# A change to a kernel

A Trainium2 kernel in Tile for eight cores. Each change is traced through the code before it is run; then its result is given, and at the end why.

## The inputs

From the reference program:

~~~python
kernel_name = 'mk_recurrent_d1_jaxref_r4_c8fdad'
~~~

The reference program's inputs, by name, type and shape, before any split over the cores:

~~~text
L0_attn_x: bfloat16 [4, 1024, 256]
L0_attn_w_qkv: bfloat16 [768, 256]
L0_attn_w_out: bfloat16 [256, 256]
L0_ffn_wqkv: bfloat16 [2, 256, 1536]
L0_ffn_q_scale: bfloat16 [2, 64]
L0_ffn_k_scale: bfloat16 [2, 64]
L0_ffn_wo: bfloat16 [2, 512, 256]
L0_ffn_ln_g: bfloat16 [2, 256]
L0_ffn_ln_b: bfloat16 [2, 256]
L0_ffn_w1: bfloat16 [2, 256, 1364]
L0_ffn_b1: bfloat16 [2, 1364]
L0_ffn_w2: bfloat16 [2, 682, 256]
L0_ffn_b2: bfloat16 [2, 256]
~~~

## The kernel

This version passes the check below.

~~~python
import numpy as np
import ml_dtypes
from concourse import mybir
import concourse.bass as bass
from contextlib import ExitStack
BF = mybir.dt.bfloat16
F32 = mybir.dt.float32
H16 = mybir.dt.float16
A = mybir.AluOpType
F = mybir.ActivationFunctionType
HID = 682
NEG = -1e20
CH = [(0, 128), (128, 128), (256, 128), (384, 128), (512, 128), (640, 42)]
def input_shard_spec():
    return {"L0_attn_x": (("core_a", "core_b"), None, None)}
def _pack(c, dt):
    off, o, parts = {}, 0, []
    for k, v in c.items():
        off[k] = (o, v.shape[1])
        parts.append(v)
        o += v.shape[1]
    return np.concatenate(parts, 1).astype(dt), off
def _consts():
    p = np.arange(128)
    col = np.arange(128)
    c = {"ident": np.eye(128)}
    perm = np.zeros((128, 256))
    for sw in range(2):
        for hh in range(2):
            for cc in range(4):
                for s in range(2):
                    for f in range(8):
                        perm[hh * 64 + cc * 16 + s * 8 + f, sw * 128 + hh * 64 + (s ^ sw) * 32 + cc * 8 + f] = 1.0
    c["perm"] = perm
    c["rep"] = (p[:, None] == col[None, :] % 32) * 1.0
    for qk in range(2):
        for hg in range(2):
            c[f"ssq{qk}{hg}"] = (col[None, :] // 8 == 8 * qk + 4 * hg + p[:, None] // 32) * 1.0
            c[f"bc{qk}{hg}"] = (p[:, None] == 8 * (8 * qk + 4 * hg + col[None, :] // 32)) * 1.0
    early = c
    c = {}
    for k in range(4):
        g = np.zeros((128, 135))
        b = np.zeros((128, 128))
        w = np.zeros((128, 128))
        for cc in range(4):
            g[32 * cc + 16, 8 * (4 * k + cc) + 7] = 1.0
            b[8 * (4 * k + cc):8 * (4 * k + cc) + 8, 32 * cc:32 * cc + 16] = 1.0
            hl = (cc % 2) * 4 + 2 * (k % 2) + cc // 2
            for d in range(16):
                w[hl * 16 + d, 32 * cc + d] = 1.0
        c[f"gden{k}"] = g
        c[f"gbc{k}"] = b
        if k < 2:
            c[f"wpad{k}"] = w
    for kd in range(2):
        m = np.full((128, 256), -1.0 / 256)
        m[p, kd * 128 + p] += 1.0
        c[f"cen{kd}"] = m
    c["oct"] = (p[:, None] % 8 == np.arange(256)[None, :] // 32) * 1.0
    c["ones256"] = np.full((128, 128), 1.0 / 256)
    late = c
    t = np.arange(-128, 512)
    f = p % 32
    inv = 1.0 / 10000.0 ** (2.0 * f / 64)
    ang = t[None, :] * inv[:, None]
    base = (2.0 * f + 0.4 * 64) / (1.4 * 64)
    sc = base[:, None] ** ((t[None, :] - 192) / 64.0)
    tl = {"lqc": (8.0 * np.cos(ang) * sc)[:, 128:], "lqs": (8.0 * np.sin(ang) * sc)[:, 128:],
          "lkc": np.cos(ang) / sc, "lks": np.sin(ang) / sc}
    f8 = p % 8
    inv8 = 1.0 / 10000.0 ** (f8 / 8.0)
    sg = np.where((p // 32) % 2 == 1, 1.0, -1.0)
    def tab(t):
        ang = t[None, :] * inv8[:, None]
        return [np.cos(ang), sg[:, None] * np.sin(ang)]
    gtab, sm = [], []
    for h in range(2):
        gtab.append(np.concatenate(tab(np.arange(512)) + tab(np.arange(-512, 0) if h else np.arange(512, 1024)), 1))
        gm = (((p % 32) // 8)[:, None] == np.arange(4)[None, :]) * 1.0
        one = lambda v: np.full((128, 1), v)
        sm.append(np.concatenate([one(float(h)), gm, one(1e-5), one(-30.0), one(15 * np.log(2.0)), one(-15.0),
                                  one(15 * np.log(2.0) + np.log(16.0)), one(0.0), np.zeros((128, 5))], 1))
    bf = ml_dtypes.bfloat16
    j, i = p[:, None], col[None, :]
    prev, own = np.where(i <= j, 0.0, NEG), np.where(i >= j, 0.0, NEG)
    none = np.full((128, 128), NEG)
    safe = {"mask": np.concatenate([prev, own, prev, own], 1), "maskq": np.concatenate([prev.T, own.T], 1)}
    sh = [np.concatenate([prev if h else none, own, prev, own, prev.T if h else none, own.T], 1) for h in range(2)]
    return (_pack(safe, bf), np.concatenate(sh, 0).astype(bf), _pack(early, bf), _pack(late, bf), _pack(tl, np.float16), np.concatenate(gtab, 0).astype(np.float16),
            np.concatenate(sm, 0).astype(np.float32))
def kernel(tc, ins, outs):
    nc = tc.nc
    class Ordered:
        def __init__(self, eng):
            self.eng = eng
        def __getattr__(self, name):
            f = getattr(self.eng, name)
            def call(*a, **k):
                r = f(*a, **k)
                tc.keep_in_program_order(r)
                return r
            return call
    V, S, G, T = Ordered(nc.vector), Ordered(nc.scalar), Ordered(nc.gpsimd), Ordered(nc.tensor)
    (safe_c, soff), safe_h, (early, eoff), (late, loff), (tl, toff), gtab, sm = _consts()
    safe_d = nc.inline_tensor(safe_c, name="csafe")
    safeh_d = nc.inline_tensor(safe_h, name="csafeh")
    early_d = nc.inline_tensor(early, name="cearly")
    late_d = nc.inline_tensor(late, name="clate")
    tl_d = nc.inline_tensor(tl, name="ctab")
    gt_d = nc.inline_tensor(gtab, name="cgtab")
    sm_d = nc.inline_tensor(sm, name="csmall")
    x = ins["L0_attn_x"][0]
    out = outs[0].rearrange("b l d -> (b l) d")
    groups = [list(range(8))]
    pid = nc.partition_id()
    half = pid % 2
    vpid = nc.vector.partition_id()
    slot = (vpid // 2) * 2
    def run(safe, flag):
        es = ExitStack()
        sb = es.enter_context(tc.sbuf_pool(name="sb", bufs=1))
        wk = es.enter_context(tc.sbuf_pool(name="wk", bufs=2)); w0 = es.enter_context(tc.sbuf_pool(name="w0", bufs=1))
        pp = es.enter_context(tc.sbuf_pool(name="pp", bufs=4))
        p4 = es.enter_context(tc.sbuf_pool(name="p4", bufs=4))
        gk = es.enter_context(tc.sbuf_pool(name="gk", bufs=1 if safe else 2))
        pS = es.enter_context(tc.psum_pool(name="pS", bufs=2))
        pA = es.enter_context(tc.psum_pool(name="pA", bufs=1))
        pM = es.enter_context(tc.psum_pool(name="pM", bufs=3))
        def mm(name="mm", shape=(128, 512), dt=F32):
            return pM.tile(list(shape), dt, name=name, tag="mm")
        S.preload_act_table_set("natural_log_exp_and_others")
        es.enter_context(nc.allow_non_contiguous_dma("tiny parameter vectors"))
        ld = nc.sync.dma_start
        xt = sb.tile([128, 8, 256], BF, name="xt")
        ld(out=xt[:, 4:8, :], in_=x[bass.ds(half * 512, 512), :].rearrange("(a p) d -> p a d", p=128))
        ld(out=xt[:, 0:4, :], in_=x[bass.ds(512 - half * 512, 512), :].rearrange("(a p) d -> p a d", p=128))
        sm_t = sb.tile([128, 16], F32, name="smt")
        ld(out=sm_t[:], in_=sm_d[bass.ds(half * 128, 128), :])
        ce = sb.tile([128, early.shape[1]], BF, name="ce")
        ld(out=ce[:], in_=early_d[:, :])
        wqkv, wvl, wo, w1, w2 = [], [], [], [], []
        def load_qkv(l):
            t = p4.tile([128, 2, 1024], BF, name=f"wqkr{l}", tag="k4")
            ld(out=t[:], in_=ins["L0_ffn_wqkv"][l].rearrange("(k p) e -> p k e", p=128)[:, :, 0:1024])
            wqkv.append(t)
            t = sb.tile([128, 2, 512], BF, name=f"wv{l}")
            ld(out=t[:], in_=ins["L0_ffn_wqkv"][l].rearrange("(k p) e -> p k e", p=128)[:, :, 1024:1536])
            wvl.append(t)
        def load_ffn(l):
            t = sb.tile([128, 4, 256], BF, name=f"wo{l}")
            ld(out=t[:], in_=ins["L0_ffn_wo"][l].rearrange("(k p) e -> p k e", p=128))
            wo.append(t)
            t = sb.tile([128, 2, 2 * HID], BF, name=f"w1{l}")
            ld(out=t[:], in_=ins["L0_ffn_w1"][l].rearrange("(k p) e -> p k e", p=128))
            w1.append(t)
            t = sb.tile([128, 6, 256], BF, name=f"w2{l}")
            ld(out=t[:, 0:5, :], in_=ins["L0_ffn_w2"][l][0:640].rearrange("(k p) e -> p k e", p=128))
            ld(out=t[0:42, 5, :], in_=ins["L0_ffn_w2"][l][640:682])
            w2.append(t)
        load_qkv(0)
        qs32 = sb.tile([32, 2, 2, 2], BF, name="qs32")
        ld(out=qs32[:, 0], in_=ins["L0_ffn_q_scale"].rearrange("l (s f) -> f l s", f=32))
        ld(out=qs32[:, 1], in_=ins["L0_ffn_k_scale"].rearrange("l (s f) -> f l s", f=32))
        ct = sb.tile([128, tl.shape[1]], H16, name="ct")
        ld(out=ct[:], in_=tl_d[:, :])
        wg = ins["L0_attn_w_qkv"]
        wst = p4.tile([128, 6, 256], BF, name="wst", tag="k4")
        ld(out=wst[:], in_=wg.rearrange("(a p) d -> p a d", p=128))
        gt_t = sb.tile([128, 2048], H16, name="gtt", tag="gs")
        ld(out=gt_t[:], in_=gt_d[bass.ds(half * 128, 128), :])
        cl_t = sb.tile([128, late.shape[1]], BF, name="clt")
        ld(out=cl_t[:], in_=late_d[:, :])
        load_ffn(0)
        lgb = sb.tile([128, 2, 2, 2], BF, name="lgb")
        ld(out=lgb[:, 0], in_=ins["L0_ffn_ln_g"].rearrange("l (k p) -> p l k", p=128))
        ld(out=lgb[:, 1], in_=ins["L0_ffn_ln_b"].rearrange("l (k p) -> p l k", p=128))
        b1t = sb.tile([128, 4, 6], BF, name="b1t")
        b1v = ins["L0_ffn_b1"].rearrange("l (a h) -> (l a) h", a=2)
        for a in range(4):
            ld(out=b1t[:, a, 0:5], in_=b1v[a, 0:640].rearrange("(k p) -> p k", p=128))
        ld(out=b1t[0:42, :, 5], in_=b1v[:, 640:682].rearrange("a p -> p a"))
        b2t = sb.tile([128, 2, 2], BF, name="b2t")
        ld(out=b2t[:], in_=ins["L0_ffn_b2"].rearrange("l (k p) -> p l k", p=128))
        load_qkv(1)
        load_ffn(1)
        wos = sb.tile([128, 2, 256], BF, name="wos")
        ld(out=wos[:], in_=ins["L0_attn_w_out"].rearrange("(a p) d -> p a d", p=128))
        b2r = sb.tile([1, 256], BF, name="b2r")
        ld(out=b2r[:], in_=ins["L0_ffn_b2"][1:2, :])
        hflag = sm_t[:, 0:1]
        czero = sm_t[:, 10:11]
        eps, cg, cln, cl, clk = (sm_t[:, k:k + 1] for k in (5, 6, 7, 8, 9))
        if safe:
            sc_t = sb.tile([128, safe_c.shape[1]], BF, name="sct")
            ld(out=sc_t[:], in_=safe_d[:, :])
            sh_t = sb.tile([128, 768], BF, name="sht")
            ld(out=sh_t[:], in_=safeh_d[bass.ds(half * 128, 128), :])
        def C(n):
            for tt, of in ((ce, eoff), (cl_t, loff), (ct, toff)) + (((sc_t, soff),) if safe else ()):
                if n in of:
                    o, w = of[n]
                    return tt[:, o:o + w]
        ident = C("ident")
        wqkp = []
        def permute_qk(l, engs):
            t = sb.tile([128, 2, 2, 4, 128], BF, name=f"wqkp{l}", tag="wqkp")
            for qk in range(2):
                for kd in range(2):
                    for s in range(2):
                        engs[qk].tensor_copy(t[:, kd, qk].rearrange("p (hg s) (c f) -> p s hg c f", s=2, f=32)[:, s],
                                             wqkv[l][:, kd, qk * 512:qk * 512 + 512].rearrange("p (hg c s f) -> p s hg c f", c=4, s=2, f=32)[:, s])
            wqkp.append(t)
        def warm(n):
            t = mm("warm")
            for _ in range(n):
                T.matmul(t[:], ident, ce[:, 0:512], start=True, stop=True)
        def ecopy(eng, out_, in_):
            if eng is S:
                S.activation(out_, in_, F.Copy)
            else:
                eng.tensor_copy(out_, in_)
        st = sb.tile([128, 8, 6], F32, name="st")
        mv = sb.tile([128, 8, 2], F32, name="mv")
        rs = sb.tile([128, 8], F32, name="rs")
        xn = p4.tile([128, 8, 256], H16, name="xn", tag="k4")
        xnT = sb.tile([128, 2, 1024], H16, name="xnT", tag="xg")
        identh = sb.tile([128, 128], H16, name="identh")
        vt = sb.tile([128, 5, 8, 66], H16, name="vt")
        gV = sb.tile([128, 8, 16, 32], H16, name="gV")
        G.memset(vt[:, 1:5, :, 64:66], 1.0)
        G.tensor_copy(vt[:, 0, :, 64:66], hflag.unsqueeze(1).to_broadcast([128, 8, 2]))
        XF0 = sb.tile([128, 2, 642], H16, name="XF0", tag="XF")
        def norm_stats(hb):
            for a in range(4 * hb, 4 * hb + 4):
                V.bn_stats(st[:, a, :], xt[:, a, :])
                V.bn_aggr(mv[:, a, :], st[:, a, :])
            sl = slice(4 * hb, 4 * hb + 4)
            S.activation(rs[:, sl], mv[:, sl, 1], F.Ln, bias=eps)
            S.activation(rs[:, sl], rs[:, sl], F.Exp, scale=-0.5)
        def norm_apply(hb):
            for a in range(4 * hb, 4 * hb + 4):
                V.tensor_scalar(out=xn[:, a, :], in0=xt[:, a, :], scalar1=mv[:, a, 0:1], scalar2=rs[:, a:a + 1],
                                op0=A.subtract, op1=A.mult)
        def norm_turn(hb):
            for kd in range(2):
                pt = mm("xtp", (128, 512), H16)
                for a in range(4):
                    T.transpose(pt[:, a * 128:a * 128 + 128], xn[:, 4 * hb + a, kd * 128:kd * 128 + 128], identh[:])
                if hb:
                    V.tensor_copy(XF0[:, kd, 129:641], pt[:])
                else:
                    V.tensor_scalar(out=XF0[:, kd, 0:129], in0=pt[:, 383:512], scalar1=hflag, scalar2=None, op0=A.mult)
                S.activation(xnT[:, kd, 512 * hb:512 * hb + 512], pt[:], F.Copy)
        warm(10)
        V.tensor_copy(identh[:], ident)
        norm_stats(1)
        norm_apply(1)
        permute_qk(0, (G, V))
        norm_turn(1)
        norm_stats(0)
        rp = mm("repp", (128, 8))
        T.matmul(rp[:], C("rep")[0:32], qs32[:].rearrange("p a b c -> p (a b c)"), start=True, stop=True)
        qskf = sb.tile([128, 2, 2, 2], F32, name="qskf")
        V.tensor_copy(qskf[:].rearrange("p a b c -> p (a b c)"), rp[:])
        qskn = sb.tile([128, 2, 2, 2], F32, name="qskn")
        V.tensor_scalar(out=qskn[:], in0=qskf[:], scalar1=-1.0, scalar2=None, op0=A.mult)
        tabs_l = {}
        def prep(l, qk):
            cn, sn, w_ = (("lqc", "lqs", 512), ("lkc", "lks", 640))[qk]
            tb = sb.tile([128, 4, w_], H16, name=f"tab{l}{qk}", tag=f"tab{qk}")
            s1, s2, n2 = qskf[:, qk, l, 0:1], qskf[:, qk, l, 1:2], qskn[:, qk, l, 1:2]
            for k, (src, sc) in enumerate(((cn, s1), (cn, s2), (sn, s1), (sn, n2))):
                V.tensor_scalar(out=tb[:, k, :], in0=C(src), scalar1=sc, scalar2=None, op0=A.mult)
            tabs_l[l, qk] = tb
        lgf = sb.tile([128, 2, 2, 2], F32, name="lgf")
        b2f = sb.tile([128, 2, 2], F32, name="b2f")
        b1f = sb.tile([128, 4, 6], F32, name="b1f")
        def small():
            G.tensor_copy(lgf[:], lgb[:])
            G.tensor_copy(b2f[:], b2t[:])
            G.tensor_copy(b1f[:, :, 0:5], b1t[:, :, 0:5])
            G.tensor_copy(b1f[0:42, :, 5:6], b1t[0:42, :, 5:6])
        def exchange(src, n, name):
            ev = p4.tile([128, 8, n], H16, name=f"ev{name}", tag="k4") if n > 64 else sb.tile([128, 8, n], H16, name=f"ev{name}")
            with tc.collective(replica_groups=groups, shared_outs=[ev[:]], sems=1) as cc:
                (recv,) = cc.sems
                cc.remote_dma_broadcast_einops(ev[:], src, remote_sem=recv, repeat="R p f -> S p R f")
                cc.wait_inc(recv, 16, acquire=[ev[:]])
            return ev
        gQ = sb.tile([128, 2, 4, 512], H16, name="gQ")
        gK = sb.tile([128, 2, 1024], H16, name="gK")
        wqT = sb.tile([128, 2, 2, 2, 2, 128], BF, name="wqT")
        wvT = sb.tile([128, 2, 256], BF, name="wvT")
        def gproj(th, ch, qk):
            tabs = [gt_t[:, (2 * (1 - th) + k) * 512:(2 * (1 - th) + k) * 512 + 512] for k in range(2)]
            eng = G if qk and not ch and not th else V
            ts = []
            for sw in range(2):
                p = mm("gp2")
                for kd in range(2):
                    T.matmul(p[:], wqT[:, kd, qk, ch, sw, :], xnT[:, kd, 512 * th:512 * th + 512], start=(kd == 0), stop=(kd == 1))
                r = gk.tile([128, 512], H16, name=f"gr{sw}")
                ecopy(S, r[:], p[:])
                t = gk.tile([128, 512], H16, name=f"gt{sw}")
                eng.tensor_tensor(out=t[:], in0=r[:], in1=tabs[sw], op=A.mult)
                ts.append(t)
            if qk:
                eng.tensor_tensor(out=gK[:, ch, 512 * th:512 * th + 512], in0=ts[0][:], in1=ts[1][:], op=A.add)
            else:
                t = gk.tile([128, 512], H16, name="gq", tag="gr0")
                V.tensor_tensor(out=t[:], in0=ts[0][:], in1=ts[1][:], op=A.add)
                def masks(cs, eng):
                    for c in cs:
                        eng.tensor_scalar(out=gQ[:, ch, c, :], in0=t[:], scalar1=sm_t[:, 1 + c:2 + c], scalar2=None, op0=A.mult)
                masks((0, 1) if ch == 0 else range(4), G)
                return lambda: masks((2, 3), V)
        def gval(a):
            p = mm("gv")
            for b in range(2):
                for kd in range(2):
                    T.matmul(p[:, b * 256:b * 256 + 256], xnT[:, kd, (a + b) * 128:(a + b) * 128 + 128], wvT[:, kd, :], start=(kd == 0), stop=(kd == 1))
            ecopy(S, gV[:, a:a + 2, :, 0:16], p[:].rearrange("p (b h d) -> p b h d", b=2, d=16))
        def wq_prep(kd):
            for qk in (1, 0):
                pt = mm("wqp")
                for ch in range(2):
                    T.matmul(pt[:, ch * 256:ch * 256 + 256], wst[:, 2 * qk + ch, kd * 128:kd * 128 + 128], C("perm"), start=True, stop=True)
                ecopy(S, wqT[:, kd, qk].rearrange("p a b c -> p (a b c)"), pt[:])
            pt = mm("wvp", (128, 256), BF)
            for a in range(2):
                T.transpose(pt[:, a * 128:a * 128 + 128], wst[:, 4 + a, kd * 128:kd * 128 + 128], ident)
            ecopy(S, wvT[:, kd, :], pt[:])
        late_w = sb.tile([128, 1536], BF, name="late_w")
        woN = late_w[:, 0:512].rearrange("p (a b) -> p a b", a=2)
        woT = late_w[:, 512:1536].rearrange("p (a b) -> p a b", a=4)
        gOn = sb.tile([128, 4, 512], H16, name="gOn")
        dens = sb.tile([128, 128], F32, name="dens")
        def wo_turn():
            pt = mm("woT", (128, 2, 256), BF)
            for ch in range(2):
                for a in range(2):
                    T.transpose(pt[:, ch, a * 128:a * 128 + 128], wos[:, a, ch * 128:ch * 128 + 128], ident)
            V.tensor_copy(woN, pt[:])
        def wo_spread():
            for ch in range(2):
                pt = mm("woP")
                for g in range(2):
                    T.matmul(pt[:, g * 256:g * 256 + 256], C(f"wpad{g}"), woN[:, ch, :], start=True, stop=True)
                V.tensor_copy(woT[:, 2 * ch:2 * ch + 2, :].rearrange("p a b -> p (a b)"), pt[:])
        if safe:
            nident = sb.tile([128, 16], BF, name="nident")
            V.tensor_scalar(out=nident[:], in0=ident[:, 0:16], scalar1=-1.0, scalar2=None, op0=A.mult)
        def transpose_max(mx, n):
            mT = (sb if n == 16 else w0).tile([128, 512], BF, name=f"mT{n}")
            V.memset(mT[:], 0.0)
            p = mm("mTp", (n, 512), BF)
            for b in range(4):
                T.transpose(p[:, b * 128:b * 128 + 128], mx[:, b, :], ident)
            V.tensor_copy(mT[0:n], p[:])
            return mT
        def pick(h):
            return nident[:, h:h + 1].to_broadcast([128, 128])
        def global_max():
            bg(len(pieces))
            mx = w0.tile([128, 4, 16], BF, name="gmx")
            for ch in range(2):
                for hh in range(2):
                    rows = slice(64 * hh, 64 * hh + 64)
                    for c in range(4):
                        for b in range(4):
                            p = pS.tile([128, 2, 512], F32, name="gmp", tag="S")
                            for k in range(2):
                                T.matmul(p[:, k, :], gQ[rows, ch, c, b * 128:b * 128 + 128], gK[rows, ch, 512 * k:512 * k + 512], start=True, stop=True)
                            h = ch * 8 + hh * 4 + c
                            V.tensor_reduce(out=mx[:, b, h:h + 1], in_=p[:].rearrange("p a b -> p (a b)"), op=A.max, axis=mybir.AxisListType.X)
            return transpose_max(mx, 16)
        def gstream():
            units = [(qh, g, m) for qh in range(2) for g in range(4) for m in (4, 5, 6, 7, 0, 1, 2, 3)]
            avs, done, posts = {}, [], []
            def post_a(qh, g, gO):
                dn = mm("gdn", (128, 32))
                for j in range(8):
                    T.matmul(dn[:], C(f"gden{g}")[:, 7 - j:135 - j], gO[:, 32 * j:32 * j + 32], start=(j == 0), stop=(j == 7))
                r = slice(32 * g, 32 * g + 32)
                rd = dens[r, 32 * qh:32 * qh + 32]
                V.reciprocal(rd, dn[r])
                grb = gk.tile([128, 8, 32], BF, name="grb")
                V.tensor_tensor(out=grb[r], in0=C("oct").rearrange("p (j t) -> p j t", j=8)[r], in1=rd.unsqueeze(1).to_broadcast([32, 8, 32]), op=A.mult)
                posts.append(lambda: post_b(qh, g, gO, grb))
            def post_b(qh, g, gO, grb):
                r = slice(32 * g, 32 * g + 32)
                bp = mm("gbp", (128, 256))
                T.matmul(bp[:], C(f"gbc{g}")[r], grb[r].rearrange("p j t -> p (j t)"), start=True, stop=True, tile_position=(32 * g, 0))
                V.tensor_tensor(out=gOn[:, g, 256 * qh:256 * qh + 256], in0=gO[:], in1=bp[:], op=A.mult)
            def finish(k):
                for _ in range(k):
                    (qh, g, m), P = done.pop(0)
                    if m == 4:
                        avs[qh, g] = pA.tile([128, 256], F32, name="gav", tag="gav")
                    av = avs[qh, g]
                    for pos in range(4):
                        cc, hh = pos // 2, pos % 2
                        head = (g // 2) * 8 + hh * 4 + 2 * (g % 2) + cc
                        T.matmul(av[32 * pos:32 * pos + 32, :], gV[:, m, head, :], P[:, hh, cc, :], start=(m == 4), stop=(m == 3), tile_position=(0, 32 * pos))
                    if m == 3:
                        gO = gk.tile([128, 256], BF, name="gO")
                        V.tensor_copy(gO[:], av[:])
                        posts.append(lambda qh=qh, g=g, gO=gO: post_a(qh, g, gO))
            gmT = global_max() if safe else None
            for n, (qh, g, m) in enumerate(units):
                ch = g // 2
                sps = pS.tile([128, 2, 2, 256], F32, name="gSp", tag="S")
                for cc in range(2):
                    for hh in range(2):
                        rows = slice(64 * hh, 64 * hh + 64)
                        T.matmul(sps[:, hh, cc, :], gK[rows, ch, m * 128:m * 128 + 128], gQ[rows, ch, 2 * (g % 2) + cc, 256 * qh:256 * qh + 256], start=True, stop=not safe)
                        if safe:
                            T.matmul(sps[:, hh, cc, :], pick(ch * 8 + hh * 4 + 2 * (g % 2) + cc), gmT[:, 256 * qh:256 * qh + 256], start=False, stop=True)
                P = pp.tile([128, 2, 2, 256], BF, name="gP", tag="gP")
                S.activation(P[:], sps[:], F.Exp, scale=0.25, bias=czero if safe else cg)
                done.append(((qh, g, m), P))
                if n % 2:
                    if posts:
                        posts.pop(0)()
                    if n > 1:
                        finish(2)
                yield len(units) - 1 - n
            finish(2)
            yield -1
            while posts:
                posts.pop(0)()
        stream = gstream()
        def fill(n):
            for _ in range(n):
                next(stream, None)
        def layer(l, XF, halo, plan):
            def wcol(qk, hg, s):
                return lambda kd: wqkp[l][:, kd, qk, 2 * hg + s, :]
            e1 = S if l == 0 else V
            qr = w0.tile([128, 4, 512], H16, name="qr", tag="tA")
            kr = w0.tile([128, 4, 640], H16, name="kr", tag="tB")
            q2 = w0.tile([128, 4, 512], BF, name="q2", tag="tC")
            k2 = w0.tile([128, 4, 640], BF, name="k2", tag="tE")
            def proj(qk):
                for ci in range(4):
                    p = mm("qp")
                    w = wcol(qk, ci // 2, ci % 2)
                    T.matmul(p[:], w(0), XF[:, 0, 129:641], start=True, stop=False)
                    T.matmul(p[:, 1:512], w(1), XF[:, 1, 129:640], start=False, stop=True)
                    if qk:
                        ecopy(V if ci == 2 else S, kr[:, ci, 128:640], p[:])
                        (G if ci < 1 else V).tensor_tensor(out=k2[:, ci, 128:640], in0=kr[:, ci, 128:640], in1=kr[:, ci, 128:640], op=A.mult)
                    else:
                        ecopy(V if ci == 2 else S, qr[:, ci, :], p[:])
                        V.tensor_tensor(out=q2[:, ci, :], in0=qr[:, ci, :], in1=qr[:, ci, :], op=A.mult)
            def vproj(b, eng):
                p = mm("vp")
                for kd in range(2):
                    T.matmul(p[:], XF[:, kd, 1 - kd + 128 * b:129 - kd + 128 * b], wvl[l][:, kd, :], start=(kd == 0), stop=(kd == 1))
                ecopy(eng, vt[:, b, :, 0:64], p[:].rearrange("p (h d) -> p h d", d=64))
            proj(1)
            bg(plan.get("bg0", 0))
            if l == 0:
                prep(0, 1)
            fill(plan.get("proj", 0))
            halo(XF)
            ph = mm("khp")
            pc = mm("c0p", (128, 8))
            for ci in range(4):
                w = wcol(1, ci // 2, ci % 2)
                for kd in range(2):
                    T.matmul(ph[:, ci * 128:ci * 128 + 128], w(kd), XF[:, kd, 1 - kd:129 - kd], start=(kd == 0), stop=(kd == 1))
            for n in range(8):
                w = wcol(n // 4, n % 4 // 2, n % 2)
                for kd in range(2):
                    T.matmul(pc[:, n:n + 1], w(kd), XF[:, kd, 129 - kd:130 - kd], start=(kd == 0), stop=(kd == 1))
            ecopy(S, kr[:, :, 0:128], ph[:].rearrange("p (c t) -> p c t", c=4))
            cz = w0.tile([128, 8], F32, name="c0")
            V.tensor_copy(cz[:], pc[:])
            V.tensor_copy(kr[:, :, 128], cz[:, 4:8])
            V.tensor_tensor(out=k2[:, :, 0:129], in0=kr[:, :, 0:129], in1=kr[:, :, 0:129], op=A.mult)
            proj(0)
            V.tensor_copy(qr[:, :, 0], cz[:, 0:4])
            V.tensor_tensor(out=q2[:, :, 0], in0=qr[:, :, 0], in1=qr[:, :, 0], op=A.mult)
            if l == 0:
                prep(0, 0)
            sq = w0.tile([128, 640], F32, name="sq", tag="f3")
            rq = w0.tile([128, 640], BF, name="rq")
            fill(plan.get("proj0", 0))
            sp = mm("ssqp")
            for n, (qk, ci) in enumerate([(1, c) for c in range(4)] + [(0, c) for c in range(4)]):
                T.matmul(sp[:], C(f"ssq{qk}{ci // 2}"), k2[:, ci, 128:640] if qk else q2[:, ci, :], start=(n == 0), stop=(n == 7))
            V.tensor_scalar(out=sq[:, 128:640], in0=sp[:], scalar1=1e-24, scalar2=None, op0=A.max)
            sp2 = mm("ssqh", (128, 128))
            for ci in range(4):
                T.matmul(sp2[:], C(f"ssq1{ci // 2}"), k2[:, ci, 0:128], start=(ci == 0), stop=(ci == 3))
            V.tensor_scalar(out=sq[:, 0:128], in0=sp2[:], scalar1=1e-24, scalar2=None, op0=A.max)
            fill(plan.get("proj1", 0))
            if l:
                for b in (2, 3, 4):
                    vproj(b, V)
            S.activation(sq[:], sq[:], F.Ln, scale=2.0 ** 30)
            S.activation(rq[:], sq[:], F.Exp, scale=-0.5, bias=cln)
            if l == 0:
                rest = gproj(1, 0, 0)
            Q = w0.tile([128, 4, 512], H16, name="Q", tag="tQ")
            K = w0.tile([128, 4, 640], H16, name="K", tag="tK")
            def spread(hg):
                bs = wk.tile([128, 1152], BF, name="bs")
                for n, (c0, c1, d0, c) in enumerate(((128, 640, 128, f"bc1{hg}"), (0, 128, 0, f"bc1{hg}"), (128, 640, 640, f"bc0{hg}"))):
                    bk = mm("rkb", (128, c1 - c0))
                    T.matmul(bk[:], C(c), rq[:, c0:c1], start=True, stop=True)
                    ecopy(S, bs[:, d0:d0 + c1 - c0], bk[:])
                return bs
            def rope(hg, bs):
                kn = w0.tile([128, 2, 640], H16, name="kn")
                qn = w0.tile([128, 2, 512], H16, name="qn")
                two = lambda ap, w: ap.unsqueeze(1).to_broadcast([128, 2, w])
                V.tensor_tensor(out=kn[:], in0=kr[:, 2 * hg:2 * hg + 2, :], in1=two(bs[:, 0:640], 640), op=A.mult)
                t1 = w0.tile([128, 2, 640], H16, name="t3")
                t2 = w0.tile([128, 2, 640], H16, name="t4")
                V.tensor_tensor(out=t1[:], in0=kn[:], in1=tabs_l[l, 1][:, 0:2, :], op=A.mult)
                V.tensor_tensor(out=t2[:], in0=kn[:], in1=tabs_l[l, 1][:, 2:4, :], op=A.mult)
                for s in range(2):
                    (V if hg else G).tensor_tensor(out=K[:, 2 * hg + s, :], in0=t1[:, s, :], in1=t2[:, 1 - s, :], op=A.add)
                V.tensor_tensor(out=qn[:], in0=qr[:, 2 * hg:2 * hg + 2, :], in1=two(bs[:, 640:1152], 512), op=A.mult)
                t1 = w0.tile([128, 2, 512], H16, name="t5")
                t2 = w0.tile([128, 2, 512], H16, name="t6")
                V.tensor_tensor(out=t1[:], in0=qn[:], in1=tabs_l[l, 0][:, 0:2, :], op=A.mult)
                V.tensor_tensor(out=t2[:], in0=qn[:], in1=tabs_l[l, 0][:, 2:4, :], op=A.mult)
                for s in range(2):
                    V.tensor_tensor(out=Q[:, 2 * hg + s, :], in0=t1[:, s, :], in1=t2[:, 1 - s, :], op=A.add)
            On = w0.tile([128, 4, 512], H16, name="On", tag="tC")
            rdl = dens[:, 64 + 32 * l:96 + 32 * l].rearrange("p (s n) -> p s n", n=4)
            ots = {}
            def local_max(hg):
                mx = w0.tile([128, 4, 4], BF, name="lmx")
                for c in range(4):
                    rows = slice(32 * c, 32 * c + 32)
                    for b in range(4):
                        p = mm("lmp", (128, 256))
                        T.matmul(p[:], ident, sh_t[:, 512:768] if b == 0 else C("maskq"), start=True, stop=False)
                        for s in range(2):
                            T.matmul(p[:], Q[rows, 2 * hg + s, b * 128:b * 128 + 128], K[rows, 2 * hg + s, b * 128:b * 128 + 256], start=False, stop=(s == 1))
                        V.tensor_reduce(out=mx[:, b, c:c + 1], in_=p[:], op=A.max, axis=mybir.AxisListType.X)
                return transpose_max(mx, 4)
            lm = {}
            def scores(hg, qh):
                sps = [pS.tile([128, 2, 4, 128], F32, name="Sp", tag="S") for _ in range(2)]
                if safe:
                    lm[hg] = local_max(hg)
                    for c in range(4):
                        T.matmul(sps[c // 2][:, c % 2].rearrange("p a b -> p (a b)"), ident, sh_t[:, 0:512] if qh == 0 else C("mask"), start=True, stop=False)
                for kb, o, n, c0 in ((2 * qh, 0, 1, 0), (2 * qh + 1, 1, 2, 0), (2 * qh + 2, 3, 1, 1)):
                    for s in range(2):
                        for c in range(4):
                            rows = slice(32 * c, 32 * c + 32)
                            q0 = 256 * qh + 128 * c0
                            T.matmul(sps[c // 2][:, c % 2, o:o + n, :], K[rows, 2 * hg + s, kb * 128:kb * 128 + 128],
                                     Q[rows, 2 * hg + s, q0:q0 + 128 * n], start=(s == 0 and not safe), stop=(s == 1 and not safe))
                if safe:
                    for c in range(4):
                        pk = pick(c)
                        for o, b in ((0, 0), (1, 0), (2, 1), (3, 1)):
                            T.matmul(sps[c // 2][:, c % 2, o, :], pk, lm[hg][:, (2 * qh + b) * 128:(2 * qh + b) * 128 + 128], start=False, stop=(o == 3))
                Ps = []
                for sp in sps:
                    P = pp.tile([128, 2, 4, 128], BF, name="P", tag="P")
                    S.activation(P[:], sp[:], F.Exp, bias=czero if safe else cl)
                    Pv = P[:].rearrange("p e (a o) i -> p e a o i", o=2)
                    for o, sg in ((0, -1), (1, 1)):
                        G.affine_select(out=Pv[:, :, :, o, :], in_=Pv[:, :, :, o, :], pattern=[[0, 2], [0, 2], [sg, 128]], base=0,
                                        channel_multiplier=-sg, compare_op=A.is_ge, fill=0.0)
                    Ps.append(P)
                return Ps
            def values(pr, qh, P):
                ot = mm("ot", (128, 2, 2, 65))
                for e in range(2):
                    h = 2 * pr + e
                    for qb in range(2):
                        for i in range(2):
                            T.matmul(ot[:, qb, e, :], P[:, e, 2 * qb + i, :], vt[:, 2 * qh + qb + i, h, 0:65], start=(i == 0), stop=(i == 1))
                rd = rdl[:, 2 * pr + qh, :].rearrange("p (a b) -> p a b", a=2)
                V.reciprocal(rd, ot[:, :, :, 64])
                on = wk.tile([128, 2, 2, 64], H16, name="on")
                V.tensor_tensor(out=on[:], in0=ot[:, :, :, 0:64], in1=rd.unsqueeze(3).to_broadcast([128, 2, 2, 64]), op=A.mult)
                return on
            def turn(hg, qh, ons):
                for k, on in enumerate(ons):
                    oT = mm("oT", (128, 256), H16)
                    for qb in range(2):
                        T.transpose(oT[:, qb * 128:qb * 128 + 128], on[:, qb].rearrange("p a b -> p (a b)"), identh[:])
                    V.tensor_copy(On[:, 2 * hg + k, 256 * qh:256 * qh + 256], oT[:])
            XA = w0.tile([128, 2, 514], H16, name="XA")
            hcn = w0.tile([128, 2, 2, 512], H16, name="hcn", tag="tE")
            hc, hn = hcn[:, 0], hcn[:, 1]
            def out_half(qh):
                c0 = 256 * qh
                p = mm("wop", (128, 2, 256))
                for o in range(2):
                    for pr in range(4):
                        T.matmul(p[:, o, :], wo[l][:, pr, o * 128:o * 128 + 128], On[:, pr, c0:c0 + 256], start=(pr == 0), stop=(pr == 3))
                V.tensor_tensor(out=XA[:, :, 1 + c0:257 + c0], in0=p[:], in1=XF[:, :, 129 + c0:385 + c0], op=A.add)
            def ln_a(qh):
                c0, c1 = ((0, 257), (257, 512))[qh]
                n = c1 - c0
                hv = hc[:, :, c0:c1]
                for o in range(2):
                    p = mm("cp", (128, n))
                    for kd in range(2):
                        T.matmul(p[:], C(f"cen{kd}")[:, o * 128:o * 128 + 128], XA[:, kd, 1 - kd + c0:1 - kd + c1], start=(kd == 0), stop=(kd == 1))
                    ecopy((V, S)[o], hv[:, o, :], p[:])
                h2 = wk.tile([128, 2, n], BF, name="h2", tag="t1")
                V.tensor_tensor(out=h2[:], in0=hv, in1=hv, op=A.mult)
                return c0, c1, n, hv, h2
            def ln_b(c0, c1, n, hv, h2):
                p = mm("varp", (128, n))
                for o in range(2):
                    T.matmul(p[:], C("ones256"), h2[:, o, :], start=(o == 0), stop=(o == 1))
                lv = wk.tile([128, n], F32, name="lv", tag="t2")
                rst = wk.tile([128, n], H16, name="rst", tag="rst")
                S.activation(lv[:], p[:], F.Ln, bias=eps)
                S.activation(rst[:], lv[:], F.Exp, scale=-0.5)
                nv = hn[:, :, c0:c1]
                V.tensor_tensor(out=nv, in0=hv, in1=rst[:].unsqueeze(1).to_broadcast([128, 2, n]), op=A.mult)
                for o in range(2):
                    V.tensor_scalar(out=nv[:, o, :], in0=nv[:, o, :], scalar1=lgf[:, 0, l, o:o + 1], scalar2=lgf[:, 1, l, o:o + 1],
                                    op0=A.mult, op1=A.add)
            bss = [spread(0)]
            rope(0, bss[0])
            if l == 0:
                rest()
            bss.append(spread(1))
            fill(plan.get("norm", 0))
            bg(plan.get("bg1", 0))
            for b in ((1, 0) if l else (4, 3)):
                vproj(b, S)
            fill(plan.get("rope", 0))
            steps = [(0, 1), (1, 1), (0, 0), (1, 0)]
            Ps = {0: scores(*steps[0])}
            rope(1, bss[1])
            if l == 0:
                fill(2)
                for b in (2, 1, 0):
                    vproj(b, S)
                bg(2)
                fill(2)
                bg(1)
            fill(plan.get("att0", 0))
            ons = {}
            for i in range(1, 5):
                if i < 4:
                    Ps[i] = scores(*steps[i])
                if i >= 2:
                    turn(*steps[i - 2], ons.pop(i - 2))
                hg, qh = steps[i - 1]
                ons[i - 1] = [values(2 * hg + k, qh, P) for k, P in enumerate(Ps.pop(i - 1))]
                if l == 0 and i in (1, 2):
                    prep(1, 2 - i)
                if l == 1 and i < 3:
                    (wo_turn, wo_spread)[i - 1]()
                if i == 3:
                    out_half(1)
                    ev = exchange(XA[:, 1, 505:513], 8, f"a{l}")
                    if l == 0:
                        bg(1)
                        small()
                if i < 4:
                    fill(plan.get("att", 0))
                if i == 1:
                    bg(plan.get("bg3", 0))
            fill(plan.get("att4", 0))
            la = ln_a(1)
            turn(*steps[3], ons.pop(3))
            fill(plan.get("ln0", 0))
            if l == 0:
                permute_qk(1, (G, G))
            out_half(0)
            ln_b(*la)
            fill(plan.get("ln1", 0))
            V.tensor_scalar(out=XA[:, 1, 0:1], in0=ev[:, bass.ds(slot, 1), 7], scalar1=hflag, scalar2=None, op0=A.mult)
            la = ln_a(0)
            fill(plan.get("ln", 0))
            ln_b(*la)
            S.preload_act_table_set("gelu_and_others")
            warm(6)
            ht = w0.tile([128, 6, 512], BF, name="ht", tag="tB")
            gl = w0.tile([128, 6, 512], BF, name="gl", tag="tK")
            def gate(c2):
                pg = pS.tile([128, 2, 512], F32, name="pg", tag="S")
                for ci in (2 * c2, 2 * c2 + 1):
                    c0, cw = CH[ci]
                    for kd in range(2):
                        T.matmul(pg[0:cw, ci % 2, :], w1[l][:, kd, HID + c0:HID + c0 + cw], hn[:, kd, :], start=(kd == 0), stop=(kd == 1))
                for ci in (2 * c2, 2 * c2 + 1):
                    cw = CH[ci][1]
                    S.activation(gl[0:cw, ci, :], pg[0:cw, ci % 2, :], F.Gelu, bias=b1f[0:cw, 2 * l + 1, ci:ci + 1])
            def up(ci):
                c0, cw = CH[ci]
                pa = mm("ap")
                for kd in range(2):
                    T.matmul(pa[0:cw], w1[l][:, kd, c0:c0 + cw], hn[:, kd, :], start=(kd == 0), stop=(kd == 1))
                V.scalar_tensor_tensor(out=ht[0:cw, ci, :], in0=pa[0:cw], scalar=b1f[0:cw, 2 * l, ci:ci + 1], in1=gl[0:cw, ci, :],
                                       op0=A.add, op1=A.mult)
            gate(0)
            gate(1)
            up(0)
            gate(2)
            up(1)
            S.preload_act_table_set("natural_log_exp_and_others")
            if l == 0:
                bg(len(pieces))
            for ci in range(2, 6):
                up(ci)
                if ci < 4:
                    fill(plan.get("ffn", 0))
            fill(2 * plan.get("ffn", 0))
            if l == 1:
                return XA, ht
            XN = sb.tile([128, 2, 642], H16, name="XF1", tag="XF")
            for o in range(2):
                p = mm("w2p")
                for ci, (c0, cw) in enumerate(CH):
                    T.matmul(p[:], w2[l][0:cw, ci, o * 128:o * 128 + 128], ht[0:cw, ci, :], start=(ci == 0), stop=(ci == 5))
                V.scalar_tensor_tensor(out=XN[:, o, 129:641], in0=p[:], scalar=b2f[:, l, o:o + 1], in1=XA[:, o, 1:513], op0=A.add, op1=A.add)
            fill(plan.get("w2", 0))
            xs = sb.tile([128, 2, 129], H16, name="xs")
            V.tensor_copy(xs[:], XN[:, :, 512:641])
            ev = exchange(xs[:].rearrange("p a b -> p (a b)"), 258, "x")
            def halo_x(XN):
                V.tensor_scalar(out=XN[:, :, 0:129], in0=ev[:, bass.ds(slot, 1), :].rearrange("p o (a b) -> p (o a) b", a=2), scalar1=hflag, scalar2=None, op0=A.mult)
            return XN, halo_x
        pieces = [lambda: wq_prep(0), lambda: wq_prep(1), lambda: gproj(1, 0, 1), lambda: (gval(4), gval(6)),
                  lambda: gproj(0, 0, 1), lambda: (gval(0), gval(2)), lambda: gproj(1, 1, 1), lambda: gproj(1, 1, 0), lambda: gproj(0, 1, 1)]
        def bg(n):
            for piece in [pieces.pop(0) for _ in range(min(n, len(pieces)))]:
                piece()
        def halo_0(XF):
            norm_apply(0)
            norm_turn(0)
            G.memset(gV[:], 1.0)
        X1, halo_x = layer(0, XF0, halo_0, {"bg0": 2, "bg1": 1, "att": 2, "bg3": 1, "att4": 2, "ln0": 2, "ln1": 1, "ln": 2, "ffn": 1, "w2": 3})
        XA, ht = layer(1, X1, halo_x, {"proj": 2, "proj0": 2, "proj1": 1, "norm": 1, "rope": 1, "att0": 3, "att": 2, "att4": 2, "ln0": 1, "ln1": 1, "ln": 2, "ffn": 1})
        ones1 = sb.tile([1, 128], BF, name="ones1")
        G.memset(ones1[:], 1.0)
        if not safe:
            okt = sb.tile([128, 128], F32, name="okt")
            okc = sb.tile([128, 1], F32, name="okc")
            okb = sb.tile([128, 8], BF, name="okb")
            okh = sb.tile([128, 8], H16, name="okh")
            evf = sb.tile([128, 8, 8], H16, name="evf")
        fin = sb.tile([128, 4, 256], BF, name="fin", tag="XF")
        fS = sb.tile([128, 4, 256], F32, name="fS", tag="gs")
        ex = p4.tile([128, 4, 256], F32, name="ex", tag="k4")
        evs = [p4.tile([128, 8, 256], BF, name=f"every{t}", tag="k4") for t in range(3)]
        evs.append(sb.tile([128, 8, 256], BF, name="every3", tag="xg"))
        ov = out.rearrange("(r t p) d -> t p r d", r=8, t=4)
        def silu(t):
            h, e, u = fS[:, t:t + 2, :], ex[:, 0:2, :], ex[:, 2:4, :]
            V.tensor_scalar(out=u, in0=h, scalar1=0.0, scalar2=None, op0=A.min)
            V.tensor_scalar(out=h, in0=h, scalar1=0.0, scalar2=None, op0=A.max)
            V.tensor_tensor(out=e, in0=u, in1=h, op=A.subtract)
            yield
            S.activation(e, e, F.Exp)
            V.tensor_tensor(out=u, in0=u, in1=e, op=A.mult)
            V.tensor_tensor(out=h, in0=h, in1=u, op=A.add)
            yield
            S.activation(u, e, F.Ln, bias=1.0)
            S.activation(e, u, F.Exp, scale=-1.0)
            V.tensor_tensor(out=h, in0=h, in1=e, op=A.mult)
            yield
        gates = (k for t in (0, 2) for k in silu(t))
        for t in range(4):
            p = mm("fp", (128, 256))
            for ci, (c0, cw) in enumerate(CH):
                T.matmul(p[:], ht[0:cw, ci, t * 128:t * 128 + 128], w2[1][0:cw, ci, :], start=(ci == 0), stop=False)
            T.matmul(p[:], ones1[:], b2r[:], start=False, stop=False)
            for o in range(2):
                T.matmul(p[:, o * 128:o * 128 + 128], XA[:, o, 1 + t * 128:129 + t * 128], identh[:], start=False, stop=(o == 1))
            V.tensor_copy(fS[:, t, :], p[:])
            if t:
                next(gates)
            fill(2)
        sps = {}
        def out_part(t, gs):
            for g in gs:
                if g == 0:
                    sps[t] = mm("sp", (128, 256))
                T.matmul(sps[t][:], gOn[:, g, t * 128:t * 128 + 128], woT[:, g, :], start=(g == 0), stop=(g == 3))
        def gate_part(t):
            pr_ = wk.tile([128, 256], F32, name="pr_", tag="t2")
            V.tensor_tensor(out=pr_[:], in0=sps[t][:], in1=fS[:, t, :], op=A.mult)
            V.tensor_tensor(out=fin[:, t, :], in0=pr_[:], in1=xt[:, 4 + t, :], op=A.add)
        def final(qh, more):
            check = not safe and not more
            shared = [evs[t][:] for t in (2 * qh, 2 * qh + 1)] + ([evf[:]] if check else [])
            with tc.collective(replica_groups=groups, shared_outs=shared, sems=len(shared)) as cc:
                for k in range(2):
                    t = 2 * qh + k
                    out_part(t, range(4) if more else (3,))
                    gate_part(t)
                    cc.remote_dma_broadcast_einops(evs[t][:], fin[:, t, :], remote_sem=cc.sems[k], repeat="R p f -> S p R f")
                if check:
                    V.tensor_scalar(out=okt[:], in0=dens[:], scalar1=1e-30, scalar2=None, op0=A.is_ge)
                    V.scalar_tensor_tensor(out=okt[:], in0=dens[:], scalar=1e20, in1=okt[:], op0=A.is_le, op1=A.mult)
                    V.tensor_reduce(out=okc[:], in_=okt[:], op=A.min, axis=mybir.AxisListType.X)
                    V.tensor_copy(okb[:], okc[:].to_broadcast([128, 8]))
                    p = mm("okp", (128, 8))
                    T.matmul(p[:], C("ones256"), okb[:], start=True, stop=True)
                    V.tensor_copy(okh[:], p[:])
                    cc.remote_dma_broadcast_einops(evf[:], okh[:], remote_sem=cc.sems[2], repeat="R p f -> S p R f")
                if more:
                    while True:
                        left = next(stream)
                        next(gates, None)
                        if left == 0:
                            for t in (2, 3):
                                out_part(t, range(3))
                        if left < 0:
                            break
                    for _ in stream:
                        pass
                if check:
                    cc.wait_inc(cc.sems[2], 16, acquire=[evf[:]])
                for k in range(2):
                    cc.wait_inc(cc.sems[k], 16, acquire=[evs[2 * qh + k][:]])
            if check:
                sums = sb.tile([1, 1], F32, name="sums")
                V.tensor_reduce(out=sums[:], in_=evf[0:1, :, 0], op=A.add, axis=mybir.AxisListType.X)
                V.tensor_scalar(out=flag[:], in0=sums[:], scalar1=256.0, scalar2=None, op0=A.mult)
            for t in (2 * qh, 2 * qh + 1):
                nc.sync.dma_start(out=ov[t], in_=evs[t][:])
        final(0, True)
        final(1, False)
        es.close()
    with tc.sbuf_pool(name="keep", bufs=1) as keep:
        flag = keep.tile([1, 1], mybir.dt.int32, name="flag")
        run(False, flag)
        good = nc.values_load(flag[:], min_val=0, max_val=1024)
        with tc.If(good < 1024):
            run(True, None)
~~~

## The check

Each version is built for the chip and then run in the instruction-level simulator with its race detector on. The run must end, and the outputs must be finite and agree with the reference within bounds. A version can fail by a data race, a semaphore race, a deadlock, NaN or inf, wrong values, a read of memory that it has not written, or a refusal by the build. The simulator fills memory that was never written with NaN and refuses most reads of bytes that still belong to an earlier tile. Tile gives a tile its slot at its first write; tiles of one tag take their slots in the order in which the code first writes them, while other ready work may be reordered; a deadlock over slots is found when the kernel is built.

## Change 1, to the kernel above

~~~diff
--- before.py
+++ after.py
@@ -308,13 +308,14 @@
             if qk:
                 eng.tensor_tensor(out=gK[:, ch, 512 * th:512 * th + 512], in0=ts[0][:], in1=ts[1][:], op=A.add)
             else:
-                t = gk.tile([128, 512], H16, name="gq", tag="gr0")
+                t = w0.tile([128, 512], H16, name="gq", tag="f3")
                 V.tensor_tensor(out=t[:], in0=ts[0][:], in1=ts[1][:], op=A.add)
                 def masks(cs, eng):
                     for c in cs:
                         eng.tensor_scalar(out=gQ[:, ch, c, :], in0=t[:], scalar1=sm_t[:, 1 + c:2 + c], scalar2=None, op0=A.mult)
-                masks((0, 1) if ch == 0 else range(4), G)
-                return lambda: masks((2, 3), V)
+                if ch:
+                    masks(range(4), G)
+                return lambda cs: masks(cs, V)
         def gval(a):
             p = mm("gv")
             for b in range(2):
@@ -630,7 +631,7 @@
             bss = [spread(0)]
             rope(0, bss[0])
             if l == 0:
-                rest()
+                rest(range(4) if safe else (0, 1))
             bss.append(spread(1))
             fill(plan.get("norm", 0))
             bg(plan.get("bg1", 0))
@@ -639,14 +640,13 @@
             fill(plan.get("rope", 0))
             steps = [(0, 1), (1, 1), (0, 0), (1, 0)]
             Ps = {0: scores(*steps[0])}
+            if l == 0:
+                fill(2)
+                vproj(2, S)
             rope(1, bss[1])
             if l == 0:
-                fill(2)
-                for b in (2, 1, 0):
-                    vproj(b, S)
+                rest(() if safe else (2, 3))
                 bg(2)
-                fill(2)
-                bg(1)
             fill(plan.get("att0", 0))
             ons = {}
             for i in range(1, 5):
@@ -668,8 +668,9 @@
                         small()
                 if i < 4:
                     fill(plan.get("att", 0))
-                if i == 1:
-                    bg(plan.get("bg3", 0))
+                if l == 0 and i < 3:
+                    bg(1)
+                    vproj(2 - i, S)
             fill(plan.get("att4", 0))
             la = ln_a(1)
             turn(*steps[3], ons.pop(3))
@@ -740,7 +741,7 @@
             norm_apply(0)
             norm_turn(0)
             G.memset(gV[:], 1.0)
-        X1, halo_x = layer(0, XF0, halo_0, {"bg0": 2, "bg1": 1, "att": 2, "bg3": 1, "att4": 2, "ln0": 2, "ln1": 1, "ln": 2, "ffn": 1, "w2": 3})
+        X1, halo_x = layer(0, XF0, halo_0, {"bg0": 2, "bg1": 1, "att0": 1, "att": 2, "bg3": 1, "att4": 2, "ln0": 2, "ln1": 1, "ln": 2, "ffn": 1, "w2": 3})
         XA, ht = layer(1, X1, halo_x, {"proj": 2, "proj0": 2, "proj1": 1, "norm": 1, "rope": 1, "att0": 3, "att": 2, "att4": 2, "ln0": 1, "ln1": 1, "ln": 2, "ffn": 1})
         ones1 = sb.tile([1, 128], BF, name="ones1")
         G.memset(ones1[:], 1.0)
~~~

### Trace

1. The diff, hunk by hunk.
 - gproj: `gq` moves from pool `gk`, tag `gr0`, to `w0`, tag `f3` (one slot, shared with `sq`). For `ch == 0` no mask is issued inside gproj. The returned lambda takes `cs` and masks on V.
 - After `rope(0, ...)`: `rest(range(4) if safe else (0, 1))`.
 - After the first `scores`: `fill(2)` and `vproj(2, S)` move ahead of `rope(1, ...)`. Then come `rest(() if safe else (2, 3))` and `bg(2)`. The second `fill(2)`, the `bg(1)` and vproj of blocks 1 and 0 leave this place.
 - Attention loop, layer 0: for i = 1 and 2, `bg(1)` then `vproj(2 - i, S)`. The `bg3` call goes.
 - Plan of layer 0: `att0` is 1. `bg3` stays in the dict unread.

2. Space and slot of `f3`. `sq` is [128, 640] F32, 2560 B per partition. `gq` is [128, 512] H16, 1024 B. The slot takes the larger, so `w0` does not grow, and `gr0` still holds `r` at 1024 B. No sum is needed.

3. Could `f3` deadlock, with a new tile written while an old one still has a reader later in program order? All compute queues keep program order. Non-safe sequence:
 - sq(l0), last read by `S.activation(rq[:], sq[:], F.Exp, ...)`;
 - gq#1, written by `rest = gproj(1, 0, 0)`, which follows that line;
 - gq#1 reads at rest((0, 1)) and rest((2, 3)), the latter after `rope(1, ...)`;
 - gq#2 from `gproj(1, 1, 0)`, whenever that piece is popped;
 - sq(l1) in layer 1.
 The pieces are popped as 2 (bg0: wq_prep 0 and 1), 1 (bg1: gproj(1,0,1)), 2 (gval(4), gval(6) and gproj(0,0,1)), 1 at i=1 (gval(0), gval(2)), 1 at i=2 (gproj(1,1,1)), 1 at i=3 (gproj(1,1,0)). So gq#2 comes after rest((2, 3)). Its readers are `masks(range(4), G)` in the same piece, before sq(l1). The order closes.

4. The same in the safe run. The first `next(stream)` enters `global_max`, whose `bg(len(pieces))` empties the list, gproj(1,1,0) included. That first fill is now ahead of `rope(1)` and of the second rest. A reader of gq#1 left after it would make a cycle. In safe the first call is rest(range(4)), before `spread(1)`, and the second is rest(()), whose loop has no trip. So gq#1 is finished before gq#2. Later `bg(1)` calls pop `min(1, 0)` pieces and do nothing.

5. Does `global_max` read unwritten gQ? It reads every `gQ[rows, ch, c, ...]`. Channel 0 has c = 0..3 from rest(range(4)); channel 1 has c = 0..3 from the piece just run. gK gets both halves of both channels from four pieces: one at bg1, three in this bg. Written throughout. Its scratch `gmx`, `mT16` is not used by `rope`.

6. The stream against its inputs, non-safe. Unit n has m in the order 4, 5, 6, 7, 0, 1, 2, 3.
 - fill(2) before rope(1): n=0 and 1, g=0, m=4 and 5. They read gQ c = 0, 1 (rest((0, 1))) and gK columns 512..767 (gproj(1,0,1) at bg1, earlier). At n=1, `if n > 1` is false, so gV is not read.
 - bg(2) then writes gV 4..7 and gK columns 0..511 of channel 0.
 - `att0` 1: n=2, m=6.
 - i=1, fill 2: n=3 finishes units m=4, 5, with gV 4 and 5 written. n=4, m=0 reads gK columns 0..127, written. Then bg(1) writes gV 0..3.
 - i=2: n=5 finishes m=6, 7; n=6 is m=2. Then gK channel 1, th=1.
 - i=3: bg(1) writes gQ channel 1; n=7 finishes m=0, 1, gV written at i=1. n=8 is g=1, reading c = 2, 3, written by rest((2, 3)).
 - att4 n=9, 10; ln0 11, 12; ln1 13; ln 14, 15. At the first ffn fill n=16, ch=1: gQ and gK th=1 are there, and `bg(len(pieces))` has run gproj(0,1,1) just before.
 gV's columns 16..31 come from `G.memset(gV[:], 1.0)` in halo_0, ahead of every gval. Nothing is read before its writer.

7. The gP ring (tag `gP`, 4 slots). Before n=3's finish, P0..P3 live; n=3 finishes 0 and 1 before n=4 allocates. Four is enough, and the finish at n=3 depends only on earlier instructions.

8. One fewer unit per run: is gOn complete when `final(0, True)` reads it? Layer 0 consumes 2+1+6+2+2+1+2+4+3 = 23. Layer 1 consumes 2+2+1+1+1+3+6+2+1+1+2+4 = 26, giving 49. The four output tiles add 8, giving 57. The qh=0 group g=3 ends at unit 31, finished at n=33, with post_a at 35 and post_b at 37. 38 units suffice, and 57 are done. In final, units 57..63 remain, so `left == 0` is still met there. By n=63 groups 0..2 of qh=1 are posted (unit 55 finishes at 57, posts at 59 and 61). The remaining gates need three steps and get eight.

9. vt blocks. `values` reads `vt[:, 2 * qh + qb + i, ...]`. Steps 0 and 1 have qh=1, blocks 2, 3, 4. Blocks 4 and 3 are written before the scores, and block 2 by `vproj(2, S)` after them, all ahead of i=1. Steps 2 and 3 have qh=0, blocks 0, 1, 2, first read at i=3. Block 1 is written at the end of i=1 (2 - 1) and block 0 at the end of i=2. Block 0 reads XF columns 0..128, filled by halo_0 earlier. XF0 is alive until XF1. In layer 1 the new branch is off, and its vproj calls are unchanged.

10. PSUM. `scores` takes both `S` slots; its two Exp reads precede the gSp of the moved fill on S. gproj, vproj and the posts take `mm` slots of three, each evacuated right after its group, so no tile is held across another's need. Each accumulation group has its own bank-sized tile, so a `first_mm` cannot clear another group's bits; the Trainium skill limits that clearing to the output's own bank and quadrants.

11. Operands of the moved masks: V, in0 H16 in SBUF, a [128, 1] F32 pointer scalar from sm_t, output H16 in SBUF, all starting at partition 0. The Vector page's hang condition needs two SBUF tensor inputs in different quadrants; there is one tensor input. Legal. V before gQ's readers on T, and sq's reads on S before gq's write on V, are dependencies on tiles, which Tile turns into waits.

12. rope(1) delayed behind fill and vproj: `bss[1]` lives in `wk` tag `bs`, two slots, and no further `bs` is taken before rope(1). Scores of hg=1 come at i=1, after it. The activation functions moved are Exp and Copy, all ahead of `preload_act_table_set("gelu_and_others")`. The exchange at i=3 keeps its semaphore lines and its place before bg(1).

13. Weighing: no fault was found. The riskiest access is gq#1 held in the one-slot `f3` until rest((2, 3)). It is closed for the fast run by gproj(1,1,0) being popped only at i=3, and for the safe run by `rest(range(4) if safe else (0, 1))`. The forecast is a pass.

Verdict before the run: it passes the check (chance of passing: 93 in 100).

### Result

The version passed the check.

## Why change 1 passed

A near version deadlocked:

~~~text
concourse.bass_interp.DeadlockException: Deadlock detected!
Tile gq_3262 (needed by I-3263, InstTensorTensor from kernel.py::100) is waiting for a slot of tag 'f3' of pool 'w0' (bufs=1); all of that tag's slots are held by gq_2983.
Tile gmp_3292 (needed by I-3293, InstMatmult from kernel.py::100) is waiting for a slot of tag 'S' of pool 'pS' (bufs=2); all of that tag's slots are held by gmp_3284, gmp_3288.
If the tiles on a line above must be live at the same time, raise bufs= for their tag or give some of them another tag.
[cut]
~~~

From that version to this one:

~~~diff
--- before.py
+++ after.py
@@ -632,5 +632,5 @@
             rope(0, bss[0])
             if l == 0:
-                rest((0, 1))
+                rest(range(4) if safe else (0, 1))
             bss.append(spread(1))
             fill(plan.get("norm", 0))
@@ -646,5 +646,5 @@
             rope(1, bss[1])
             if l == 0:
-                rest((2, 3))
+                rest(() if safe else (2, 3))
                 bg(2)
             fill(plan.get("att0", 0))
~~~

The easiest place to break was the single `f3` slot of `w0`. The `gq` of `rest = gproj(1, 0, 0)` keeps it until its last mask, and the `gq` of the piece `gproj(1, 1, 0)` needs it next.

In the safe run the first `next(stream)` enters `global_max`, whose `bg(len(pieces))` runs that piece at once. This change puts that `fill(2)` ahead of the second `rest`. The call `rest(range(4) if safe else (0, 1))` issues all four masks before the fill, and `rest(() if safe else (2, 3))` then adds none.

The near version had `rest((0, 1))` and `rest((2, 3))` in both runs. The message shows `gq_3262` waiting for `f3`, held by `gq_2983`, and `gmp` tiles, which only `global_max` in the safe run writes. `V` keeps program order, so the add into the new `gq` stood ahead of the masks that would free the old one. The `gmp` wait likely follows: their `tensor_reduce` is queued on `V` behind that add.

The fast run may split the masks, because `gproj(1, 1, 0)` is popped only at `i == 3`.

The deciding rule, that a one-slot tag is not reused until its holder's last reader is done, comes from the message together with the code's order on `V`.

On a chip. No chip run of this version is shown, and a pass in the simulator leaves that open.

The trace in hindsight. The forecast was right. Step 4 decided it: it saw that the fill in the safe run empties `pieces` ahead of the second `rest`, and that a reader left behind it "would make a cycle". The near version's message shows that cycle.

Step 10 is false in "Each accumulation group has its own bank-sized tile". In `gval` one `p` holds two groups, `b` 0 and 1, and each bank of `gSp` holds two, `cc` 0 and 1. They are harmless because each group stops before the next in its bank starts. In `finish` one `gav` holds four groups that are open at once; they are harmless because each writes its own 32-partition quadrant.

The unit counts recount correctly: 23, 26 and 8 make 57. The pass settles the `f3` doubt for the build of both runs.

To carry over. When a tile moves to a one-slot tag and its last reads are deferred, check in every build variant that no call between its write and those reads, here a `fill` that runs `bg(len(pieces))`, allocates the same tag.
